# A change to a kernel

A Trainium2 kernel in raw Bass. Each change is traced through the code before it is run; then its result is given, and at the end why.

## The inputs

From the reference program:

~~~python
kernel_name = 'mk_decoder_preln_d4_seqx_r8_0f6668'
~~~

The reference program's inputs, by name, type and shape:

~~~text
x: float32 [64, 64, 128]
ctx_1024: float32 [64, 64, 128]
L0_attn_Wq: float32 [128, 128]
L0_attn_Wk: float32 [128, 128]
L0_attn_Wv: float32 [128, 128]
L0_attn_Wo: float32 [128, 128]
L0_attn_lq1: float32 [8]
L0_attn_lk1: float32 [8]
L0_attn_lq2: float32 [8]
L0_attn_lk2: float32 [8]
L0_attn_ln_g: float32 [16]
L0_attn_ln_b: float32 [16]
L0_ffn_q_node_w: float32 [15, 128]
L0_ffn_q_node_b: float32 [15]
L0_ffn_q_w1: float32 [16, 128, 64]
L0_ffn_q_b1: float32 [16, 64]
L0_ffn_q_w2: float32 [16, 64, 128]
L0_ffn_q_b2: float32 [16, 128]
L0_ffn_k_node_w: float32 [15, 128]
L0_ffn_k_node_b: float32 [15]
L0_ffn_k_w1: float32 [16, 128, 64]
L0_ffn_k_b1: float32 [16, 64]
L0_ffn_k_w2: float32 [16, 64, 128]
L0_ffn_k_b2: float32 [16, 128]
L0_ffn_v_node_w: float32 [15, 128]
L0_ffn_v_node_b: float32 [15]
L0_ffn_v_w1: float32 [16, 128, 64]
L0_ffn_v_b1: float32 [16, 64]
L0_ffn_v_w2: float32 [16, 64, 128]
L0_ffn_v_b2: float32 [16, 128]
L1_attn_Wqkv: float32 [128, 384]
L1_attn_bqkv: float32 [384]
L1_attn_Wout: float32 [128, 128]
L1_attn_bout: float32 [128]
L1_xattn_q_w: float32 [128, 128]
L1_xattn_k_w: float32 [128, 128]
L1_xattn_norm_w: float32 [128]
L1_xattn_gate_w: float32 [128, 128]
L1_xattn_gate_b: float32 [128]
L1_ffn_gate_w: float32 [128, 8]
L1_ffn_gate_b: float32 [8]
L1_ffn_sh_w1: float32 [128, 512]
L1_ffn_sh_b1: float32 [512]
L1_ffn_sh_w2: float32 [512, 128]
L1_ffn_sh_b2: float32 [128]
L1_ffn_ew1: float32 [8, 128, 512]
L1_ffn_eb1: float32 [8, 512]
L1_ffn_ew2: float32 [8, 512, 128]
L1_ffn_eb2: float32 [8, 128]
L2_attn_attention_mask: int32 [4, 512]
L2_attn_Wq: float32 [128, 128]
L2_attn_bq: float32 [128]
L2_attn_Wqa: float32 [128, 128]
L2_attn_bqa: float32 [128]
L2_attn_Wk: float32 [128, 128]
L2_attn_bk: float32 [128]
L2_attn_Wka: float32 [128, 128]
L2_attn_bka: float32 [128]
L2_attn_Wv: float32 [128, 128]
L2_attn_bv: float32 [128]
L2_attn_gamma: float32 [128]
L2_attn_beta: float32 [128]
L2_xattn_wq: float32 [128, 128]
L2_xattn_bq: float32 [128]
L2_xattn_wk: float32 [128, 128]
L2_xattn_bk: float32 [128]
L2_xattn_wv: float32 [128, 128]
L2_xattn_bv: float32 [128]
L2_xattn_wo: float32 [128, 128]
L2_xattn_bo: float32 [128]
L2_ffn_W1: float32 [512, 128]
L2_ffn_b1: float32 [512]
L2_ffn_W2: float32 [128, 512]
L2_ffn_b2: float32 [128]
L3_attn_Wq: float32 [128, 128]
L3_attn_bq: float32 [128]
L3_attn_Wk: float32 [128, 128]
L3_attn_bk: float32 [128]
L3_attn_Wv: float32 [128, 128]
L3_attn_bv: float32 [128]
L3_attn_Wo: float32 [128, 128]
L3_attn_bo: float32 [128]
L3_attn_gamma: float32 [128]
L3_attn_beta: float32 [128]
L3_attn_rel_bias: float32 [16, 32, 32]
L3_xattn_wq: float32 [4, 32, 32]
L3_xattn_wk: float32 [4, 32, 32]
L3_xattn_wv: float32 [4, 32, 32]
L3_xattn_bq: float32 [128]
L3_xattn_bk: float32 [128]
L3_xattn_bv: float32 [128]
L3_ffn_wr: float32 [8, 128]
L3_ffn_w1: float32 [8, 128, 512]
L3_ffn_b1: float32 [8, 512]
L3_ffn_w2: float32 [8, 512, 128]
L3_ffn_b2: float32 [8, 128]
~~~

## The kernel

This version passes the check below. Parts that the changes do not touch are left out, as marked.

~~~python
from contextlib import ExitStack
import concourse.bass as bass
from concourse import mybir
F32 = mybir.dt.float32
BF16 = mybir.dt.bfloat16
ALU = mybir.AluOpType
ACT = mybir.ActivationFunctionType
AX = mybir.AxisListType
P = 128
NB, SL = 64, 64
NT = NB * SL // P
GT = 4
NG = NT // GT
# ... lines 14 to 28 left out
        self.sem, self.per = sem, per
    def after(self, g, k=None):
        return g * self.per + (self.per if k is None else k)
class Chain:
    def __init__(self, sem, per):
        self.sem, self.per, self.k, self.base = sem, per, 0, 0
# ... lines 35 to 44 left out
        self.sem, self.k, self.dyn = sem, 0, 0
# ... lines 46 to 167 left out
            act.wait_ge(loaded.sem, 32)
            act.dma_start(k.f0w[:, 0:1024], d["f0_w1"]).then_inc(k.f0_in, 16)
            act.dma_start(k.f0w[:, 3072:4096], d["f0_w2"]).then_inc(k.f0_in, 16)
        @block.gpsimd
        def _(pool):
            pool.memset(k.neghalf[:, :], -0.5)
    ph.close()
class Router:
    AHEAD = 2
    def __init__(self, nc, k, d, tag, shared):
        E, BT, NBAT = 8, 8, NT // 8
        self.k, self.d, self.tag, self.shared = k, d, tag, shared
        self.E, self.BT, self.NBAT, self.W = E, BT, NBAT, BT * E
        self.ph = ph = Phase(nc, tag + "r")
        self.router, self.rb = ph.sb("router", [P, E]), ph.sb("rb", [P, E])
        self.trif, self.tri, self.ones = ph.sb("trif", [P, P]), ph.sb("tri", [P, P], BF16), ph.sb("ones", [P, P], BF16)
        self.rev, self.first, self.ids = ph.sb("rev", [P, E]), ph.sb("first", [P, E]), ph.sb("ids", [P, 2, NT])
        self.stats, self.mv = ph.sb("stats", [P, BT, 6]), ph.sb("mv", [P, NT, 2])
        self.var, self.rstd = ph.sb("var", [P, NT]), ph.sb("rstd", [P, NT])
        self.nmr = ph.sb("nmr", [P, NT])
        self.lg, self.eq = ph.sb("lg", [P, 2, BT, E]), ph.sb("eq", [P, 2, BT, E])
        self.oh, self.at = ph.sb("oh", [P, 2, BT, E]), ph.sb("at", [P, 2, BT, E])
        self.sel, self.v0 = ph.sb("sel", [P, BT, E], BF16), ph.sb("v0", [P, BT, E])
        self.cnt, self.before = ph.sb("cnt", [P, NBAT, E]), ph.sb("before", [P, NBAT + 1, BT, E], BF16)
        self.top, self.key = ph.sb("top", [P, 2, NT]), ph.sb("key", [P, 2, NT])
        self.gap, self.e2, self.den = ph.sb("gap", [P, NT]), ph.sb("e2", [P, NT]), ph.sb("den", [P, NT])
        self.slotf, self.slot = ph.sb("slotf", [P, 2, NT]), ph.sb("slot", [P, 2, NT], mybir.dt.uint32)
        HALF = self.AHEAD * BT
        self.HALF, self.half_cols = HALF, 2 * HALF * RW
        if shared:
            self.pr, self.pe_ = None, ph.sb("pe", [P, BT, E])
            self.payA = ph.sb("pay", [P, self.half_cols])[:, :]
            self.xTall = k.f0w[:, 0:NB * SL].rearrange("p (g n) -> p g n", n=512)
        else:
            self.payA = k.f0w[:, 0:self.half_cols]
            xT = ph.sb("xT", [P, 2, 512])
            self.xTall = xT[:, :, :]
        self.payB = None
        c = ph.counter
        self.setup_in, self.late_in, self.ones_made, self.tri_made = c("setup_in"), c("late_in"), c("ones_made"), c("tri_made")
        self.links = ph.links("dve_links")
        self.var_ready, self.rstd_ready = c("var_ready"), c("rstd_ready")
        self.nmr_ready = c("nmr_ready")
        self.xn_ready, self.copied, self.padded = c("xn_ready"), c("copied"), c("padded")
        self.x_turned, self.xT_ready, self.logits = c("x_turned", 2), c("xT_ready", 2), c("logits")
        self.picked, self.placed, self.gap_ready, self.e2_ready = c("picked"), c("placed"), c("gap_ready"), c("e2_ready")
        self.logits_taken, self.places_taken = c("logits_taken"), c("places_taken")
        self.slot_ready, self.scattered = c("slot_ready"), c("scattered", 16)
    def banks(self, turned, logits, places):
        self.turned, self.LG, self.places = turned, logits, places
    def pay(self, b):
        flat_pay = self.payA if b < self.AHEAD else self.payB
        lo = self.BT * (b % self.AHEAD)
        return flat_pay.rearrange("p (c t n) -> p c t n", c=2, n=RW)[:, :, lo:lo + self.BT, :]
    def span(self, b):
        return slice(self.BT * b, self.BT * b + self.BT)
    def load(self, sp):
        d, tag = self.d, self.tag
        sp.dma_start(self.router[:, :], d[f"{tag}_router"]).then_inc(self.setup_in.sem, 16)
        sp.dma_start(self.rb[:, :], d[f"{tag}_rb"]).then_inc(self.setup_in.sem, 16)
        sp.dma_start(self.rev[:, :], d["rev"]).then_inc(self.setup_in.sem, 16)
        sp.dma_start(self.trif[:, :], d["tri_all"]).then_inc(self.setup_in.sem, 16)
        sp.dma_start(self.first[:, :], d["first"]).then_inc(self.late_in.sem, 16)
        sp.dma_start(self.ids[:, :, :], d["ids"].rearrange("p (c t) -> p c t", c=2)).then_inc(self.late_in.sem, 16)
    def prepare(self, pool):
        pool.memset(self.ones[:, :], 1.0)
        pool.memset(self.before[:, 0, :, :], 0.0).then_inc(self.ones_made.sem, 1)
        self.pad(pool, self.payA)
    def pad(self, pool, cols):
        pool.memset(cols.rearrange("p (s n) -> p s n", n=RW)[:, :, P + 2:RW], 0.0).then_inc(self.padded.sem, 1)
    def root(self, pool, b):
        s = self.span(b)
        pool.wait_ge(self.var_ready.sem, self.var_ready.after(b))
        pool.tensor_tensor(self.rstd[:, s], self.var[:, s], self.k.neghalf[:, 0:self.BT], ALU.pow).then_inc(self.rstd_ready.sem, 1)
    def scatter(self, pool, b, choices=(0, 1)):
        k, tag = self.k, self.tag
        if b == 0:
            pool.wait_ge(k.slots_in[tag], k.slots_loads[tag])
        pool.wait_ge(self.padded.sem, 1 if b < self.AHEAD else 2)
        pool.wait_ge(self.slot_ready.sem, self.slot_ready.after(b))
# ... lines 248 to 253 stand in the diff
    def link(self, v, ins, fill=None):
        ins.then_inc(self.links.sem, 1)
        self.links.k += 1
        if fill is not None:
            fill()
        v.wait_ge(self.links.sem, self.links.k)
    def begin(self, v):
        v.wait_ge(self.setup_in.sem, 64)
        v.tensor_copy(self.tri[:, :], self.trif[:, :]).then_inc(self.tri_made.sem, 1)
    def norm_stats(self, v, b):
        k, s = self.k, self.span(b)
        for j in range(self.BT):
            last = v.bn_stats(self.stats[:, j, :], k.x[:, self.BT * b + j, :])
        self.link(v, last)
        for j in range(self.BT):
            last = v.bn_aggr(self.mv[:, self.BT * b + j, :], self.stats[:, j, :])
        self.link(v, last)
        v.tensor_scalar(self.var[:, s], self.mv[:, s, 1], LN_EPS, None, ALU.add).then_inc(self.var_ready.sem, 1)
    def scale(self, v, b, j):
        if b >= self.NBAT:
            return
        if j == 0:
            v.wait_ge(self.rstd_ready.sem, self.rstd_ready.after(b))
        t = self.BT * b + j
        ins = v.tensor_scalar(self.pay(b)[:, 0, j, 0:P], self.k.x[:, t, :], self.mv[:, t, 0:1], self.rstd[:, t:t + 1], ALU.subtract, ALU.mult)
        if j == self.BT - 1:
            ins.then_inc(self.xn_ready.sem, 1)
    def shift_mean(self, v, b):
        s = self.span(b)
        v.wait_ge(self.rstd_ready.sem, self.rstd_ready.after(b))
        v.scalar_tensor_tensor(self.nmr[:, s], self.mv[:, s, 0], -1.0, self.rstd[:, s], ALU.mult, ALU.mult).then_inc(self.nmr_ready.sem, 1)
    def scale_on(self, act, b, half):
        act.wait_ge(self.nmr_ready.sem, self.nmr_ready.after(b))
        for j in range(4 * half, 4 * half + 4):
            t = self.BT * b + j
            ins = act.activation(self.pay(b)[:, 0, j, 0:P], self.k.x[:, t, :], ACT.Identity, bias=self.nmr[:, t:t + 1], scale=self.rstd[:, t:t + 1])
        if half:
            ins.then_inc(self.xn_ready.sem, 1)
    def take_logits(self, v, b, fill):
        lg, s, shape = self.lg, self.span(b), [P, self.BT, self.E]
        if b:
            v.wait_ge(self.slot_ready.sem, self.slot_ready.after(b - 1))
        v.wait_ge(self.logits.sem, self.logits.after(b))
        ins = v.tensor_tensor(lg[:, 0, :, :], self.LG[:, 0:self.W].rearrange("p (t e) -> p t e", e=self.E), bc(self.rb[:, :], 1, shape), ALU.add)
        ins.then_inc(self.logits_taken.sem, 1)
        v.wait_ge(self.logits_taken.sem, self.logits_taken.after(b))
        self.link(v, v.tensor_reduce(self.top[:, 0, s], lg[:, 0, :, :], AX.X, ALU.max), lambda: fill(0))
        if self.shared:
            v.tensor_tensor(self.pe_[:, :, :], lg[:, 0, :, :], bc(self.top[:, 0, s], 2, shape), ALU.subtract).then_inc(self.gap_ready.sem, 1)
            fill(1)
    def make_shares(self, v, b, fill):
        lg, pe_, s, shape = self.lg, self.pe_, self.span(b), [P, self.BT, self.E]
        v.wait_ge(self.e2_ready.sem, self.e2_ready.after(b))
        self.link(v, v.tensor_reduce(self.den[:, s], pe_[:, :, :], AX.X, ALU.add), lambda: fill(2))
        self.link(v, v.reciprocal(self.den[:, s], self.den[:, s]), lambda: fill(3))
        self.link(v, v.tensor_tensor(lg[:, 0, :, :], pe_[:, :, :], bc(self.den[:, s], 2, shape), ALU.mult))
        self.link(v, v.tensor_reduce(self.top[:, 0, s], lg[:, 0, :, :], AX.X, ALU.max))
    def pick(self, v, b, fill):
        lg, eq, oh, top, key = self.lg, self.eq, self.oh, self.top, self.key
        s, shape = self.span(b), [P, self.BT, self.E]
        for c in range(2):
            if c:
                self.link(v, v.tensor_reduce(top[:, 1, s], lg[:, 1, :, :], AX.X, ALU.max), lambda: fill(4))
                if not self.shared:
                    v.tensor_tensor(self.gap[:, s], top[:, 1, s], top[:, 0, s], ALU.subtract).then_inc(self.gap_ready.sem, 1)
            early = not self.shared and c == 0
            self.link(v, v.tensor_tensor(eq[:, c, :, :], lg[:, c, :, :], bc(top[:, c, s], 2, shape), ALU.is_equal),
                      lambda: fill(1 if early else 5) if early or c else None)
            self.link(v, v.tensor_tensor(eq[:, c, :, :], eq[:, c, :, :], bc(self.rev[:, :], 1, shape), ALU.mult),
                      lambda: fill(2 if early else 6) if early or c else None)
            self.link(v, v.tensor_reduce(key[:, c, s], eq[:, c, :, :], AX.X, ALU.max),
                      lambda: fill(3 if early else 7) if early or c else None)
            self.link(v, v.tensor_tensor(oh[:, c, :, :], eq[:, c, :, :], bc(key[:, c, s], 2, shape), ALU.is_equal))
            if c == 0:
                self.link(v, v.scalar_tensor_tensor(lg[:, 1, :, :], oh[:, 0, :, :], -3.0e38, lg[:, 0, :, :], ALU.mult, ALU.add))
        v.tensor_tensor(self.sel[:, :, :], oh[:, 0, :, :], oh[:, 1, :, :], ALU.add).then_inc(self.picked.sem, 1)
    def weigh(self, v, b):
        top, den, s, shape, pay = self.top, self.den, self.span(b), [P, self.BT, self.E], self.pay(b)
        v.wait_ge(self.late_in.sem, 32)
        for c in range(2):
# ... lines 334 to 412 left out
def attention(nc, k, d, tag, q, kk, vv, o=None, kv="self", width=8, qb=None, kb=None, vb=None,
# ... lines 414 to 490 left out
    with block:
# ... lines 492 to 571 left out
        def _(v):
# ... lines 573 to 742 left out
            for i in range(NS):
# ... lines 744 to 753 left out
                elif i:
# ... lines 755 to 764 left out
                elif i + 1 < NS:
# ... lines 766 to 895 left out
        def _(pe):
# ... lines 897 to 968 left out
            def early(g, t):
# ... lines 970 to 976 left out
                if t == 2 and not diff and g + 2 < NG:
                    if g and finishing:
                        turn_x(g + 2, (x_updated.sem, x_updated.after(g - 1)))
                    elif cross:
# ... lines 981 to 1327 left out
                    turn_memory(g + 1)
                project_memory(g)
            pe.wait_ge(followed.sem, SL)
            pe.wait_ge(staged.sem, staged.after(NG - 1))
            for a in range(2):
                for c in range(2):
                    last = pe.matmul(bounds[64 * c:64 * c + 64, a, :], C[:, a:a + SL], k.ident[0:NB, c:NB:2], start=True, stop=True)
            last.then_inc(limits.sem, 1)
            for g in range(NG):
                align(g)
    ph.close()
def trees(nc, k, d, tag):
    ph = Phase(nc, tag)
    NC, LV, LH = 8, 16, 64
    BT, NBAT = 8, NT // 8
    NTL = NT + LV - 1
    NQ = (NTL + 3) // 4
    RW_, RXS = 16, 5
    SCALE = float(P) ** -0.5
    WR = d["f0_leaf"].shape[1]
    nodes, nodeb = ph.sb("nodes", [P, 45]), ph.sb("nodeb", [P, 45])
    b1, b2 = ph.sb("b1", [P, NC]), ph.sb("b2", [32, P])
    leaf = ph.sb("leaf", [32, NC, P], mybir.dt.uint16)
    tri, ones = ph.sb("tri", [P, P], BF16), ph.sb("ones", [P, P], BF16)
    trif = ph.sb("trif", [P, P])
    lim, jt = ph.sb("lim", [P, NT]), ph.sb("jt", [P, NTL])
    stats, mv = ph.sb("stats", [P, NT, 6]), ph.sb("mv", [P, NT, 2])
    var, rstd, nmr = ph.sb("var", [P, NT]), ph.sb("rstd", [P, NT]), ph.sb("nmr", [P, NT])
    xn = ph.sb("xn", [P, NT, P])
    got_v = xn
    sc = ph.sb("sc", [P, BT * 3, 15])
    gy, gn = ph.sb("gy", [P, BT * 3, 15]), ph.sb("gn", [P, BT * 3, 15])
    s1, s2, s3 = ph.sb("s1", [P, BT * 3, 2]), ph.sb("s2", [P, BT * 3, 4]), ph.sb("s3", [P, BT, 3, 8])
    selq, selkv = ph.sb("selq", [P, NBAT, BT, 32]), ph.sb("selkv", [P, NT, 2, LV], BF16)
    cnt, before = ph.sb("cnt", [P, 2 * LV]), ph.sb("before", [P, NBAT + 1, BT, 2 * LV], BF16)
    places = ph.sb("places", [P, NT, 2, LV])
    total, tiles = ph.sb("total", [P, 2 * LV]), ph.sb("tiles", [P, 2, LV])
    ends, base, zz = ph.sb("ends", [P, 2, LV]), ph.sb("base", [P, 2, LV]), ph.sb("zz", [P, LV])
    more, past = ph.sb("more", [P, 2 * LV, NT], BF16), ph.sb("past", [P, 2, NTL, LV], BF16)
    who, table = ph.sb("who", [P, 2, NTL]), ph.sb("table", [P, 2, NTL], mybir.dt.int32)
    slotf, slot = ph.sb("slotf", [P, 2, NT]), ph.sb("slot", [P, 2, NT], mybir.dt.uint32)
    selneg = ph.sb("selneg", [32, NG, GN], BF16)
    h = ph.sb("h", [P, 2, GN])
    xs, xsT = ph.sb("xs", [P, RXS, 4, P]), ph.sb("xsT", [P, 2, GN])
    wt = ph.sb("wt", [P, RW_, WR])
    hs, ys = ph.sb("hs", [LH + 1, 2, GN]), ph.sb("ys", [P, 2, 4, P])
    got_k = ph.sb("got_k", [P, 2, GT, P])
    e, mx, rs = ph.sb("e", [P, GT, SL]), ph.sb("mx", [P, GT]), ph.sb("rs", [P, NG, GT])
    ebd = ph.sb("ebd", [P, 2, GT, P])
    qT = k.moe[:, 0:NB * SL].rearrange("p (g n) -> p g n", g=NG)
    kT = k.moe[:, NB * SL:2 * NB * SL].rearrange("p (g n) -> p g n", g=NG)
    selT, eT = kT[0:32, :, :], qT
    w1 = k.f0w[:, 0:1024].rearrange("p (c n) -> p c n", c=NC)
    w2 = k.f0w[:, 3072:4096].rearrange("p (c n) -> p c n", c=NC)
    H, Y, PJ, SC = ph.ps("H", [P, 2, 512]), ph.ps("Y", [P, 512]), ph.ps("PJ", [P, 512]), ph.ps("SC", [P, 512])
    XT, HS, YS = ph.ps("XT", [P, 512]), ph.ps("HS", [P, 512]), ph.ps("YS", [P, 512])
    slots, out_rows = k.leaf_slots, k.leaf_out
    def xT(g):
        lo = 1024 + 512 * g if g < 4 else 4096 + 512 * (g - 4)
        return k.f0w[:, lo:lo + 512]
    def turned(g):
        return (PJ[:, :], Y[:, :], H[:, 0, :], H[:, 1, :])[g % 4]
    def quad(j):
        return min(4, NTL - 4 * j)
    setup_in, ones_made, cleared, consts = ph.counter("setup_in"), ph.counter("ones_made"), ph.counter("cleared"), ph.counter("consts")
    var_ready, rstd_ready, nmr_ready, xn_ready = (ph.counter(n) for n in ("var_ready", "rstd_ready", "nmr_ready", "xn_ready"))
    x_turned, xT_ready, node_scores, scored = (ph.counter(n) for n in ("x_turned", "xT_ready", "node_scores", "scored"))
    sel_ready, sel_turned, selT_ready, selneg_ready = (ph.counter(n) for n in ("sel_ready", "sel_turned", "selT_ready", "selneg_ready"))
    before_ready, placed, places_taken, counted = (ph.counter(n) for n in ("before_ready", "placed", "places_taken", "counted"))
    table_ready, slot_ready, scattered = ph.counter("table_ready"), ph.counter("slot_ready"), [ph.counter(f"scattered{r}", 16) for r in range(2)]
    hidden, h_ready, tree_out, q_taken = ph.counter("hidden"), ph.counter("h_ready"), ph.counter("tree_out"), ph.counter("q_taken")
    wt_in = [ph.counter(f"wt_in{i}", 16) for i in range(RW_)]
    xs_in = [ph.counter(f"xs_in{i}", 16) for i in range(RXS)]
    xs_turned, xsT_ready, hs_out, hs_ready = (ph.counter(n) for n in ("xs_turned", "xsT_ready", "hs_out", "hs_ready"))
    ys_out, ys_ready = ph.counter("ys_out"), ph.counter("ys_ready")
    stored = [ph.counter(f"stored{i}", 16) for i in range(2)]
    k_in = [ph.counter(f"k_in{i}", 16 * GT) for i in range(2)]
    v_in = [ph.counter(f"v_in{g}", 16 * GT) for g in range(NG)]
    k_turned, kT_ready, scores, shifted, weights = (ph.counter(n) for n in ("k_turned", "kT_ready", "scores", "shifted", "weights"))
    w_turned, wT_ready, sums, values, x_updated = (ph.counter(n) for n in ("w_turned", "wT_ready", "sums", "values", "x_updated"))
    links = ph.links("dve_links")
    W = BT * 2 * LV
    NM = NG * NC
    ROWS_FROM = 23
    LAST = NM - ROWS_FROM + 5
    leaves_at = {8: 1, 14: 2, 20: 3}
    keys_at = {max(16 + 2 * g, 8 * g - 15): g for g in range(NG)}
    scores_at = {25 + 2 * g if g < NG - 1 else 42: g for g in range(NG)}
    weights_at = {27 + 2 * g if g < NG - 1 else 44: g for g in range(NG)}
    values_at = {31 + 2 * g: g for g in range(NG)}
    rows_at = lambda m: 0 <= m < 2 * NQ
    tiles_of = lambda m: range(NTL * (m // NQ) + 4 * (m % NQ), NTL * (m // NQ) + 4 * (m % NQ) + quad(m % NQ))
    slices = lambda b: slice(BT * b, BT * b + BT)
    with nc.Block() as block:
        @block.sync
        def _(sp):
            for dst, src in ((nodes[:, :], d["f0_nodes"]), (nodeb[:, :], d["f0_nodeb"]), (b1[:, :], d["f0_b1"][:, 0:NC]),
                             (b2[:, :], d["f0_b2"][0:32, 0:P]), (flat(leaf[:, :, :]), d["leaf"][0:32, 0:NC * P]),
                             (trif[:, :], d["tri_all"]), (lim[:, :], d["lim128"]), (jt[:, :], d["jt47"])):
                sp.dma_start(dst, src).then_inc(setup_in.sem, 16)
            def load_weights(n):
                r, i = n // NTL, n % NTL
                if n >= RW_:
                    sp.wait_ge(ys_out.sem, ys_out.after((n - RW_) // NTL * NQ + (n - RW_) % NTL // 4))
                at = sp.value_load(table[0:1, r, i:i + 1], min_val=0, max_val=(2 * LV - 1) * P)
                sp.dma_start(wt[:, n % RW_, :], d["f0_leaf"][bass.ds(at, P), :]).then_inc(wt_in[n % RW_].sem, 16)
            def load_slots(m):
                r, j = m // NQ, m % NQ
                if m >= RXS:
                    sp.wait_ge(xs_turned.sem, xs_turned.after(m - RXS))
                src = slots[r][4 * P * j:4 * P * j + P * quad(j), :].rearrange("(a p) c -> p a c", p=P)
                sp.dma_start(xs[:, m % RXS, 0:quad(j), :], src).then_inc(xs_in[m % RXS].sem, 16)
            def store_rows(m):
                r, j = m // NQ, m % NQ
                sp.wait_ge(ys_ready.sem, ys_ready.after(m))
                dst = out_rows[r][4 * P * j:4 * P * j + P * quad(j), :].rearrange("(a p) c -> p a c", p=P)
                sp.dma_start(dst, ys[:, m % 2, 0:quad(j), :]).then_inc(stored[m % 2].sem, 16)
            sp.wait_ge(table_ready.sem, 1)
            for m in range(4):
                for n in tiles_of(m):
                    load_weights(n)
            sp.wait_ge(scattered[0].sem, scattered[0].after(NT - 1))
            for m in range(RXS):
                load_slots(m)
            for m in range(2 * NQ):
                store_rows(m)
                if m + RXS == NQ:
                    sp.wait_ge(scattered[1].sem, scattered[1].after(NT - 1))
                if rows_at(m + RXS):
                    load_slots(m + RXS)
                if rows_at(m + 4):
                    for n in tiles_of(m + 4):
                        load_weights(n)
        @block.gpsimd
        def _(pool):
            pool.memset(ones[:, :], 1.0)
            pool.memset(before[:, 0, :, :], 0.0).then_inc(ones_made.sem, 1)
            pool.memset(zz[:, :], 0.0)
            pool.memset(selq[:, :, :, :].rearrange("p u t n -> p (u t n)"), 0.0).then_inc(consts.sem, 1)
            pool.wait_ge(consts.sem, 1)
            pool.memset(hs[LH:LH + 1, :, :], 1.0).then_inc(consts.sem, 1)
            pool.wait_ge(consts.sem, 2)
            pool.memset(ebd[:, :, :, :].rearrange("p u t n -> p (u t n)"), 0.0).then_inc(cleared.sem, 1)
            def root(b):
                pool.wait_ge(var_ready.sem, var_ready.after(b))
                pool.tensor_tensor(rstd[:, slices(b)], var[:, slices(b)], k.neghalf[:, 0:BT], ALU.pow).then_inc(rstd_ready.sem, 1)
            for b in range(NBAT):
                root(b)
            pool.wait_ge(k.leaf_in, 64)
# ... lines 1477 to 1482 stand in the diff
                if g == 0:
                    pool.wait_ge(stored[0].sem, 16 * (NQ // 2))
                    pool.wait_ge(stored[1].sem, 16 * (NQ // 2))
                if g >= 2:
                    pool.wait_ge(k_turned.sem, k_turned.after(g - 2))
                for t in range(GT):
                    pool.indirect_dma_start(out=got_k[:, g % 2, t, :], out_offset=None, in_=out_rows[0][:, :],
                                            in_offset=bass.IndirectOffsetOnAxis(ap=slot[:, 0, GT * g + t:GT * g + t + 1], axis=0))\
                        .then_inc(k_in[g % 2].sem, 16)
            pool.wait_ge(stored[0].sem, 16 * NQ)
# ... lines 1493 to 1498 stand in the diff
        @block.vector
        def _(v):
            def link(ins):
                links.link(v, ins)
            def norm(b):
                for t in range(BT * b, BT * b + BT):
                    last = v.bn_stats(stats[:, t, :], k.x[:, t, :])
                link(last)
                for t in range(BT * b, BT * b + BT):
                    last = v.bn_aggr(mv[:, t, :], stats[:, t, :])
                link(last)
                v.tensor_scalar(var[:, slices(b)], mv[:, slices(b), 1], LN_EPS, None, ALU.add).then_inc(var_ready.sem, 1)
            def shift_mean(b):
                v.wait_ge(rstd_ready.sem, rstd_ready.after(b))
                v.scalar_tensor_tensor(nmr[:, slices(b)], mv[:, slices(b), 0], -1.0, rstd[:, slices(b)], ALU.mult, ALU.mult).then_inc(nmr_ready.sem, 1)
            def decide(b):
                v.wait_ge(node_scores.sem, node_scores.after(b))
                v.tensor_tensor(sc[:, :, :].rearrange("p (t r) n -> p t (r n)", r=3), SC[:, 0:BT * 45].rearrange("p (t n) -> p t n", t=BT),
                                bc(nodeb[:, :], 1, [P, BT, 45]), ALU.add).then_inc(scored.sem, 1)
                v.wait_ge(scored.sem, scored.after(b))
                v.tensor_scalar(gy[:, :, :], sc[:, :, :], 0.0, None, ALU.is_ge)
                link(v.tensor_scalar(gn[:, :, :], sc[:, :, :], 0.0, None, ALU.is_lt))
            def split(n, src, dst):
                w = 2 << n
                v.tensor_tensor(dst[:, :, 0:2 * w:2], src[:, :, :], gn[:, :, w - 1:2 * w - 1], ALU.mult)
                return v.tensor_tensor(dst[:, :, 1:2 * w:2], src[:, :, :], gy[:, :, w - 1:2 * w - 1], ALU.mult)
            def levels(b):
                v.tensor_copy(s1[:, :, 0:1], gn[:, :, 0:1])
                link(v.tensor_copy(s1[:, :, 1:2], gy[:, :, 0:1]))
                link(split(0, s1, s2))
                link(split(1, s2, s3[:, :, :, :].rearrange("p t r n -> p (t r) n")))
                for a, g in enumerate((gn, gy)):
                    gv = g[:, :, 7:15].rearrange("p (t r) n -> p t r n", r=3)
                    v.tensor_tensor(selkv[:, slices(b), :, a:LV:2], s3[:, :, 1:3, :], gv[:, :, 1:3, :], ALU.mult)
                    last = v.tensor_tensor(selq[:, b, :, a:LV:2], s3[:, :, 0, :], gv[:, :, 0, :], ALU.mult)
                last.then_inc(sel_ready.sem, 1)
                v.wait_ge(sel_ready.sem, sel_ready.after(b))
            def count(b):
                link(v.tensor_reduce(cnt[:, :], selkv[:, slices(b), :, :].rearrange("p t r l -> p (r l) t"), AX.X, ALU.add))
                v.tensor_tensor(before[:, b + 1, :, :], before[:, b, :, :], bc(cnt[:, :], 1, [P, BT, 2 * LV]), ALU.add).then_inc(before_ready.sem, 1)
            def take_places(b):
                v.wait_ge(placed.sem, placed.after(b))
                v.tensor_copy(places[:, slices(b), :, :].rearrange("p t r l -> p (t r l)"), YS[:, 0:W]).then_inc(places_taken.sem, 1)
            def lay_tiles():
                v.wait_ge(counted.sem, 1)
                link(v.tensor_copy(total[:, :], SC[:, 0:2 * LV]))
                shape = [P, 2 * LV, NT]
                link(v.tensor_tensor(more[:, :, :], bc(total[:, :], 2, shape), bc(lim[:, :], 1, shape), ALU.is_gt))
                link(v.tensor_reduce(tiles[:, :, :].rearrange("p r l -> p (r l)"), more[:, :, :], AX.X, ALU.add))
                for r in range(2):
                    last = v.tensor_tensor_scan(ends[:, r, :], tiles[:, r, :], zz[:, :], 0.0, ALU.add, ALU.add)
                link(last)
                link(v.tensor_tensor(base[:, :, :], ends[:, :, :], tiles[:, :, :], ALU.subtract))
                link(v.tensor_scalar(base[:, :, :], base[:, :, :], float(P), -1.0, ALU.mult, ALU.add))
            def give_slots(r):
                shape = [P, NT, LV]
                link(v.tensor_tensor(places[:, :, r, :], places[:, :, r, :], bc(base[:, r, :], 1, shape), ALU.add))
                link(v.tensor_tensor(places[:, :, r, :], places[:, :, r, :], selkv[:, :, r, :], ALU.mult))
                link(v.tensor_reduce(slotf[:, r, :], places[:, :, r, :], AX.X, ALU.add))
                v.tensor_copy(slot[:, r, :], slotf[:, r, :]).then_inc(slot_ready.sem, 1)
            def make_table():
                for r in range(2):
                    shape = [P, NTL, LV]
                    last = v.tensor_tensor(past[:, r, :, :], bc(ends[:, r, :], 1, shape), bc(jt[:, :], 2, shape), ALU.is_le)
                link(last)
                for r in range(2):
                    last = v.tensor_reduce(who[:, r, :], past[:, r, :, :], AX.X, ALU.add)
                link(last)
                for r in range(2):
                    last = v.tensor_scalar(who[:, r, :], who[:, r, :], float(LV - 1), float(LV * r), ALU.min, ALU.add)
                link(last)
                v.tensor_scalar(table[:, :, :], who[:, :, :], float(P), None, ALU.mult).then_inc(table_ready.sem, 1)
            def negate(g):
                v.wait_ge(selT_ready.sem, selT_ready.after(g))
                v.tensor_scalar(selneg[:, g, :], selT[:, g, :], 1.0, -NEG, ALU.subtract, ALU.mult).then_inc(selneg_ready.sem, 1)
            def take_rows(m):
                n = P * quad(m % NQ)
                v.wait_ge(xs_turned.sem, xs_turned.after(m))
                if m >= 2:
                    v.wait_ge(hs_out.sem, hs_out.after(m - 2))
# ... lines 1579 to 1630 left out
            for i in range(LAST + 2):
# ... lines 1632 to 1642 left out
        def _(act):
# ... lines 1644 to 1693 left out
            for m in range(LAST + ROWS_FROM + 1):
                i = m - ROWS_FROM
                if m + 1 < NM:
# ... lines 1697 to 1699 left out
                if m < NM and m % NC == NC - 1:
# ... lines 1701 to 1712 left out
        def _(pe):
# ... lines 1714 to 1793 left out
            def turn_k(g):
                pe.wait_ge(k_in[g % 2].sem, k_in[g % 2].after(g // 2))
# ... lines 1796 to 1819 left out
            def weigh(g):
                pe.wait_ge(v_in[g].sem, 16 * GT)
# ... lines 1822 to 1824 left out
                elif g:
# ... lines 1826 to 1848 left out
            for m in range(LAST + ROWS_FROM + 1):
                i = m - ROWS_FROM
                if m + 1 < NM:
# ... lines 1852 to 1854 left out
                if m < NM:
# ... lines 1856 to 2537 left out
def routed(nc, k, d, tag, shared, store=None):
# ... lines 2539 to 2541 left out
    BT, NBAT = 4, NT // 4
# ... lines 2543 to 2564 left out
    cnt, before = ph.sb("cnt", [P, NBAT, E]), ph.sb("before", [P, NBAT + 1, BT, E])
# ... lines 2566 to 2598 left out
    slot_ready, scattered = ph.counter("slot_ready"), ph.counter("scattered", 16)
# ... lines 2600 to 2611 left out
    n_late = 16 * (5 if shared else 4)
    W = BT * E
    def sent_after(i):
        return 16 * sum(n for j, (_, _, n) in enumerate(groups) if j % RY == i % RY and j <= i)
    def weights(i):
        if not shared:
            e = groups[i][0]
            return w1[:, e, :], w2[:, e, :, :], b1[:, F * e:F * e + F], b2r[:, e, :]
        return parts(wt[:, i % RWT, :])
    def parts(w):
        return w[:, 0:512], w[:, 512:1024].rearrange("p (c n) -> p c n", c=F), w[:, 1024:1024 + F], w[:, 1024 + F:1024 + F + P]
    def hid(i, c, n):
        return H[:, c, 0:P * n]
    with nc.Block() as block:
        @block.sync
        def _(sp):
            sp.dma_start(router[:, :], d[f"{tag}_router"]).then_inc(setup_in.sem, 16)
            sp.dma_start(rb[:, :], d[f"{tag}_rb"]).then_inc(setup_in.sem, 16)
            sp.dma_start(rev[:, :], d["rev"]).then_inc(setup_in.sem, 16)
            sp.dma_start(tri[:, :], d["tri_all"]).then_inc(setup_in.sem, 16)
            sp.dma_start(first[:, :], d["first"]).then_inc(late_in.sem, 16)
            sp.dma_start(ids[:, :, :], d["ids"].rearrange("p (c t) -> p c t", c=2)).then_inc(late_in.sem, 16)
            if shared:
                sp.dma_start(sh, d["f1_sh"]).then_inc(late_in.sem, 16)
                sp.dma_start(m256[:, :], d["m256"]).then_inc(late_in.sem, 16)
                sp.dma_start(jt[:, :], d["jt"]).then_inc(late_in.sem, 16)
            else:
                sp.dma_start(b1[:, :], d[f"{tag}_b1"]).then_inc(late_in.sem, 16)
                sp.dma_start(b2r[:, :, :], d[f"{tag}_b2r"].rearrange("p (e n) -> p e n", e=E)).then_inc(late_in.sem, 16)
            def load_weights(i):
                if i >= RWT:
                    sp.wait_ge(y_taken.sem, y_taken.after(i - RWT))
                at_w = sp.value_load(table[0:1, 1, i:i + 1], min_val=0, max_val=(E - 1) * P)
                sp.dma_start(wt[:, i % RWT, :], d["f1_ew"][bass.ds(at_w, P), :]).then_inc(wt_in[i % RWT].sem, 16)
            def load_slots(i):
                e, lo, n = groups[i]
                if shared:
                    at_x = sp.value_load(table[0:1, 0, i:i + 1], min_val=0, max_val=E * NB * SL)
                    src = slots[bass.ds(at_x, BLK), :]
                else:
                    src = slots[NB * SL * e + P * lo:NB * SL * e + P * (lo + n), :]
                if i >= RX:
                    sp.wait_ge(ys_ready.sem, ys_ready.after(i - RX))
                sp.dma_start(xs[:, i % RX, 0:n, :], src.rearrange("(j p) c -> p j c", p=P)).then_inc(xs_in[i % RX].sem, 16)
            if shared:
                sp.wait_ge(table_ready.sem, 1)
                for i in range(RWT):
                    load_weights(i)
            sp.wait_ge(scattered.sem, scattered.after(2 * NT - 1))
            for i in range(NGR):
                load_slots(i)
                if shared and i >= RWT:
                    load_weights(i)
            for r in range(RY):
                sp.wait_ge(sent[r].sem, 16 * sent_by[r])
            src = back[0:2 * NB * SL, :].rearrange("(b t p c) n -> b p t (c n)", b=NBAT, p=P, c=2)
            for b in range(NBAT):
                sp.dma_start(got[:, BT * b:BT * b + BT, :], src[b]).then_inc(back_in[b].sem, 16)
            if store is not None:
                dst = store.rearrange("(b t p) d -> b p t d", b=NBAT, p=P)
                for b in range(NBAT):
                    sp.wait_ge(x_added.sem, x_added.after(b))
                    sp.dma_start(dst[b], k.x[:, BT * b:BT * b + BT, :]).then_inc(stored.sem, 16)
                sp.wait_ge(stored.sem, 16 * NBAT)
        @block.gpsimd
        def _(pool):
            pool.memset(ones[:, :], 1.0)
            pool.memset(before[:, 0, :, :], 0.0).then_inc(ones_made.sem, 1)
            pool.memset(payf[:, :].rearrange("p (s n) -> p s n", n=RW)[:, :, P + 2:RW], 0.0).then_inc(padded.sem, 1)
            pool.wait_ge(padded.sem, 1)
            def root(b):
                s = slice(BT * b, BT * b + BT)
                pool.wait_ge(var_ready.sem, var_ready.after(b))
                pool.tensor_tensor(rstd[:, s], var[:, s], k.neghalf[:, 0:BT], ALU.pow).then_inc(rstd_ready.sem, 1)
            root(0)
            root(1)
            root(2)
            pool.wait_ge(k.slots_in[tag], k.slots_loads[tag])
            for b in range(NBAT):
                pool.wait_ge(slot_ready.sem, slot_ready.after(b))
# ... lines 2692 to 2697 stand in the diff
                    root(b + 3)
            for i, (e, lo, n) in enumerate(groups):
                pool.wait_ge(ys_ready.sem, ys_ready.after(i))
                for t in range(n):
                    pool.indirect_dma_start(out=back[:, :], out_offset=bass.IndirectOffsetOnAxis(ap=row[:, i % RR, t:t + 1], axis=0),
                                            in_=ys[:, i % RY, t, :], in_offset=None).then_inc(sent[i % RY].sem, 16)
        @block.vector
        def _(v):
            def link(ins, fill=None):
                ins.then_inc(links.sem, 1)
                links.k += 1
                if fill is not None:
                    fill()
                v.wait_ge(links.sem, links.k)
            def norm_stats(b):
                for t in range(BT * b, BT * b + BT):
                    last = v.bn_stats(stats[:, t, :], k.x[:, t, :])
                link(last)
                for t in range(BT * b, BT * b + BT):
                    last = v.bn_aggr(mv[:, t, :], stats[:, t, :])
                link(last)
                s = slice(BT * b, BT * b + BT)
                v.tensor_scalar(var[:, s], mv[:, s, 1], LN_EPS, None, ALU.add).then_inc(var_ready.sem, 1)
            def scale(b, j):
                if b >= NBAT or j >= BT:
                    return
                if j == 0:
                    v.wait_ge(rstd_ready.sem, rstd_ready.after(b))
                t = BT * b + j
                ins = v.tensor_scalar(pay[:, 0, t, 0:P], k.x[:, t, :], mv[:, t, 0:1], rstd[:, t:t + 1], ALU.subtract, ALU.mult)
                if j == BT - 1:
                    ins.then_inc(xn_ready.sem, 1)
            def choose(b):
                s = slice(BT * b, BT * b + BT)
                shape = [P, BT, E]
                rank = pr if shared else lg[:, 0, :, :]
                v.wait_ge(logits.sem, logits.after(b))
                ins = v.tensor_tensor(lg[:, 0, s, :], LG[:, 0:W].rearrange("p (t e) -> p t e", e=E), bc(rb[:, :], 1, shape), ALU.add)
                ins.then_inc(logits_taken.sem, 1)
                v.wait_ge(logits_taken.sem, logits_taken.after(b))
                link(v.tensor_reduce(top[:, 0, s], lg[:, 0, s, :], AX.X, ALU.max), lambda: scale(b + 1, 0))
                if shared:
                    v.tensor_tensor(pe_[:, s, :], lg[:, 0, s, :], bc(top[:, 0, s], 2, shape), ALU.subtract).then_inc(gap_ready.sem, 1)
                    scale(b + 1, 1)
                    v.wait_ge(e2_ready.sem, e2_ready.after(b))
                    link(v.tensor_reduce(den[:, s], pe_[:, s, :], AX.X, ALU.add), lambda: scale(b + 1, 2))
                    link(v.reciprocal(den[:, s], den[:, s]), lambda: scale(b + 1, 3))
                    link(v.tensor_tensor(lg[:, 0, s, :], pe_[:, s, :], bc(den[:, s], 2, shape), ALU.mult))
                    link(v.tensor_reduce(top[:, 0, s], lg[:, 0, s, :], AX.X, ALU.max))
                for c in range(2):
                    if c:
                        link(v.tensor_reduce(top[:, 1, s], lg[:, 1, s, :], AX.X, ALU.max), lambda: scale(b + 1, 4))
                        if not shared:
                            v.tensor_tensor(gap[:, s], top[:, 1, s], top[:, 0, s], ALU.subtract).then_inc(gap_ready.sem, 1)
                    early = not shared and c == 0
                    link(v.tensor_tensor(eq[:, c, s, :], lg[:, c, s, :], bc(top[:, c, s], 2, shape), ALU.is_equal),
                         lambda: scale(b + 1, 1 if early else 5) if early or c else None)
                    link(v.tensor_tensor(eq[:, c, s, :], eq[:, c, s, :], bc(rev[:, :], 1, shape), ALU.mult),
                         lambda: scale(b + 1, 2 if early else 6) if early or c else None)
                    link(v.tensor_reduce(key[:, c, s], eq[:, c, s, :], AX.X, ALU.max),
                         lambda: scale(b + 1, 3 if early else 7) if early or c else None)
                    link(v.tensor_tensor(oh[:, c, s, :], eq[:, c, s, :], bc(key[:, c, s], 2, shape), ALU.is_equal))
                    if c == 0:
                        link(v.scalar_tensor_tensor(lg[:, 1, s, :], oh[:, 0, s, :], -3.0e38, lg[:, 0, s, :], ALU.mult, ALU.add))
                v.tensor_tensor(sel[:, s, :], oh[:, 0, s, :], oh[:, 1, s, :], ALU.add).then_inc(picked.sem, 1)
                v.wait_ge(late_in.sem, n_late)
                for c in range(2):
                    v.tensor_copy(pay[:, c, s, P], ids[:, c, s])
                if shared:
                    link(v.tensor_tensor(den[:, s], top[:, 0, s], top[:, 1, s], ALU.add), lambda: v.wait_ge(picked.sem, picked.after(b)))
                    link(v.tensor_scalar(den[:, s], den[:, s], 1e-9, None, ALU.add))
                else:
                    v.wait_ge(e2_ready.sem, e2_ready.after(b))
                    link(v.tensor_scalar(den[:, s], e2[:, s], 1.0, None, ALU.add), lambda: v.wait_ge(picked.sem, picked.after(b)))
                link(v.tensor_reduce(cnt[:, b, :], sel[:, s, :].rearrange("p t e -> p e t"), AX.X, ALU.add))
                v.tensor_tensor(before[:, b + 1, :, :], before[:, b, :, :], bc(cnt[:, b, :], 1, shape), ALU.add).then_inc(ones_made.sem, 1)
                if shared:
                    link(v.reciprocal(den[:, s], den[:, s]))
                    for c in range(2):
                        v.tensor_tensor(pay[:, c, s, P + 1], top[:, c, s], den[:, s], ALU.mult)
# ... lines 2778 to 2915 left out
        def _(pe):
# ... lines 2917 to 2964 left out
            for b in range(NBAT):
# ... lines 2966 to 2970 left out
                elif shared:
# ... lines 2972 to 2998 left out
            def yield_out(i):
# ... lines 3000 to 3003 left out
                elif shared:
# ... lines 3005 to 3023 left out
def mixture(nc, k, d, tag, shared, r, store=None):
# ... lines 3025 to 3027 left out
    BT, NBAT = 8, NT // 8
# ... lines 3029 to 3064 left out
    slot_ready, scattered = r.slot_ready, r.scattered
# ... lines 3066 to 3092 left out
    with nc.Block() as block:
        @block.sync
        def _(sp):
# ... lines 3096 to 3120 left out
            sp.wait_ge(scattered.sem, scattered.after(2 * NT - 1))
# ... lines 3122 to 3278 left out
        def _(pe):
# ... lines 3280 to 3345 left out
            def yield_out(i):
# ... lines 3347 to 3350 left out
                elif shared:
# ... lines 3352 to 3558 left out
~~~

## The check

Each version is built for the chip and then run in the instruction-level simulator with its race detector on. The run must end, and the outputs must be finite and agree with the reference within bounds. A version can fail by a data race, a semaphore race, a deadlock, NaN or inf, wrong values, a read of memory that it has not written, or a refusal by the build. The simulator fills memory that was never written with NaN and refuses most reads of bytes that still belong to an earlier tile.

## Change 1, to the kernel above

~~~diff
--- before.py
+++ after.py
@@ -248,6 +248,9 @@
         pool.wait_ge(self.copied.sem, self.copied.after(b))
         for c in choices:
             for j in range(self.BT):
+                n = self.BT * (2 * b + c) + j
+                if n >= 2:
+                    pool.wait_ge(self.scattered.sem, self.scattered.after(n - 2))
                 at = self.slot[:, c, self.BT * b + j:self.BT * b + j + 1]
                 pool.indirect_dma_start(out=k.slots[tag][:, :], out_offset=bass.IndirectOffsetOnAxis(ap=at, axis=0),
                                         in_=self.pay(b)[:, c, j, :], in_offset=None).then_inc(self.scattered.sem, 16)
@@ -1477,6 +1480,10 @@
             for r in range(2):
                 pool.wait_ge(slot_ready.sem, slot_ready.after(r))
                 for t in range(NT):
+                    if t >= 2:
+                        pool.wait_ge(scattered[r].sem, scattered[r].after(t - 2))
+                    elif r:
+                        pool.wait_ge(scattered[0].sem, scattered[0].after(NT - 2 + t))
                     pool.indirect_dma_start(out=slots[r][:, :], out_offset=bass.IndirectOffsetOnAxis(ap=slot[:, r, t:t + 1], axis=0),
                                             in_=xn[:, t, :], in_offset=None).then_inc(scattered[r].sem, 16)
             for g in range(NG):
@@ -1493,6 +1500,10 @@
             pool.wait_ge(stored[1].sem, 16 * NQ)
             for g in range(NG):
                 for t in range(GT):
+                    if t >= 2:
+                        pool.wait_ge(v_in[g].sem, 16 * (t - 1))
+                    elif g:
+                        pool.wait_ge(v_in[g - 1].sem, 16 * (GT - 1 + t))
                     pool.indirect_dma_start(out=got_v[:, GT * g + t, :], out_offset=None, in_=out_rows[1][:, :],
                                             in_offset=bass.IndirectOffsetOnAxis(ap=slot[:, 1, GT * g + t:GT * g + t + 1], axis=0))\
                         .then_inc(v_in[g].sem, 16)
@@ -2692,6 +2703,9 @@
                 pool.wait_ge(copied.sem, copied.after(b))
                 for c in range(2):
                     for t in range(BT * b, BT * b + BT):
+                        n = BT * (2 * b + c) + t - BT * b
+                        if n >= 2:
+                            pool.wait_ge(scattered.sem, scattered.after(n - 2))
                         pool.indirect_dma_start(out=slots[:, :], out_offset=bass.IndirectOffsetOnAxis(ap=slot[:, c, t:t + 1], axis=0),
                                                 in_=pay[:, c, t, :], in_offset=None).then_inc(scattered.sem, 16)
                 if b + 3 < NBAT:
~~~

### Trace

1. The hunks, in diff order:
- Hunk 1, `Router.scatter`: adds `n = self.BT * (2 * b + c) + j` and a Pool wait on `scattered` for `n >= 2`.
- Hunk 2, `trees`, scatter of `xn` into `slots[r]`: adds Pool waits on `scattered[r]`, or on `scattered[0]` for the first two trips of `r = 1`.
- Hunk 3, `trees`, gather into `got_v`: adds Pool waits on `v_in[g]` or `v_in[g - 1]`.
- Hunk 4, `routed`: adds `n = BT * (2 * b + c) + t - BT * b` and a Pool wait on `scattered`.
No buffer, shape, index or PSUM bank changes. Every added instruction is a Pool wait.

2. Constants: NB·SL = 4096, so NT = 4096/128 = 32, GT = 4, NG = 8. `after(g)` returns `g * self.per + self.per`. For `ph.counter("scattered", 16)`, `per` is 16, so `after(n - 2)` = 16(n − 1).

3. Hunk 4 by hand, with BT = 4 in `routed`.
- b = 0, c = 0, t = 0..3 gives n = 0..3. c = 1 gives n = 4..7. b = 1, c = 0, t = 4 gives n = 4·2 + 4 − 4 = 8.
- The last trip is b = 7, c = 1, t = 31: n = 4·15 + 31 − 28 = 63.
- So n is the running issue number, and before issue n exactly n DMAs have been issued on this semaphore.
- n = 2 waits for 16, n = 3 for 32, n = 8 for 112, n = 63 for 992.

4. Can a wait in hunk 4 never be met? At issue n, DMAs 0..n−1 will bring 16n, and the wait asks 16(n − 1). These DMAs depend on nothing later on Pool, so the value is reached. The final `sp.wait_ge(scattered.sem, scattered.after(2 * NT - 1))` asks 16·64 = 1024 and the 64 scatters still supply it. No deadlock arises here.

5. Which increments meet the wait? At n = 3 the wait asks 32. Issued so far are DMAs 0, 1 and 2, bringing up to 48. The earlier wait at n = 2 asked 16 while DMAs 0 and 1 were both in flight.
- That 16 can be all of DMA 0, all of DMA 1, or a mixture such as 9 + 7.
- The Trainium skill's DMA page states that a DMA's semaphore counts up to 16 engines finishing independently, and that two DMAs in flight on one semaphore let a wait for the earlier one pass on the later one's increments; it asks for one semaphore per in-flight slot.
- Issue order on the one Pool queue does not close this: the same page says completion is not ordered between two DMAs, even on the same engine.
- So the wait at n = 2 can be met by different increments, on the first batch, and each later wait likewise.

6. Is there a line between DMA 0 and DMA 1 that orders them? For n = 0 and n = 1 the guard `if n >= 2` adds nothing, and the inner loop holds only `pool.indirect_dma_start(...)`. Nothing stands between them. At n = 2 two are certainly permitted in flight. The finding holds on every schedule that lets them overlap, and nothing excludes that.

7. Does the printed base already wait like this? A check of its DMA waits:
- `setup_in` in the Router waits 64, which is all four loads; `first` and `ids` have their own `late_in`, waited at 32.
- `scattered` is waited only at the full count, 2·NT DMAs or NT per `r`.
- `k_in[g % 2]` is waited after all GT of a round, and round g + 2 starts only after `k_turned.after(g - 2)` for its own trip, which follows that wait in `turn_k`.
- `v_in[g]` is waited at `16 * GT`, all four.
- `wt_in`, `xs_in` and `stored` have one semaphore per slot.
- The half-way wait `16 * (NQ // 2)` on `stored[0]` and `stored[1]` would be the counterexample if several stores of one parity were in flight. The reuse of `ys[:, m % 2]` presumably holds them to one, but the lines that write `ys` are left out.
Thus the printed waits otherwise take whole groups or one DMA at a time; the new ones are of a different kind.

8. Hunk 1, BT = 8: b = 0, c = 0 gives n = 0..7; c = 1 gives 8..15; b = 1 starts at 16; b = 3, c = 1, j = 7 gives 63. With the default `choices=(0, 1)` this is the issue number. A call with `choices` out of that order would break the count, but the callers are left out, so no deadlock is claimed. The wait at n = 2 again asks 16 with two DMAs of 16 in flight: the same fault.

9. Hunk 2: r = 0, t = 2 asks `scattered[0].after(0)` = 16 with 32 on the way; t = 31 asks 16·30 = 480 with 496 on the way. For r = 1, t = 0 it asks `after(30)` = 496 with 512 on the way; t = 1 asks `after(31)` = 512, the full count and well defined. r = 1, t = 2 asks 16 of `scattered[1]` with two in flight. The full-count case is sound; the others are ambiguous.

10. Hunk 3: g = 0, t = 2 asks 16·1 = 16 of `v_in[0]` with two issued; t = 3 asks 32 with three issued. g = 1, t = 0 asks 16·3 = 48 of `v_in[0]` with 64 possible; t = 1 asks 64, the full count. g = 7, t = 3 asks 32. All reachable, the partial ones ambiguous.

11. Do the new waits damage data? The scatters write different rows, as before, and no read is moved ahead of a write. The consumers keep their full-count waits: `scattered.after(2 * NT - 1)`, `scattered[r].after(NT - 1)`, and `16 * GT` on `v_in[g]`. So values stay right and no memory race follows; the Pool program order only gets slower. A later `root(b + 3)` in `routed` is delayed, not blocked, since `var_ready` does not wait on Pool's later work.

12. Weighing: no deadlock, data race or wrong value follows from the printed lines. What remains is a wait for a partial total of a semaphore that two unordered DMAs raise, repeated at all four places. Since the race detector watches semaphores, the forecast is a semaphore race, first at whichever scatter runs with n = 2. The doubt is whether the detector treats DMAs on one Pool queue as ordered; the Trainium skill gives no support for that order.

Verdict before the run: it fails with a semaphore race (chance of passing: 17 in 100).

### Result

The version failed with a semaphore race.

~~~text
SemaphoreRace: Pool (I-5753) waits for semaphore $131 f0_scattered0 >= 16, which can be met by Pool (I-5747) (incremented it to 16) and also by Pool (I-5750) (incremented it to 32): on hardware the wait may pass after either.
~~~

## Trying a fix

Step 9 found this fault: `f0_scattered0` is `scattered[0]`, I-5753 waits for 16 at `t = 2`, and I-5747 and I-5750 are the first two scatters. A repair must wait for everything issued while allowing two in flight. Steps 5, 8 and 10 name the other places.

~~~diff
--- before.py
+++ after.py
@@ -204,4 +204,5 @@
             self.xTall = xT[:, :, :]
         self.payB = None
+        self.issued = 0
         c = ph.counter
         self.setup_in, self.late_in, self.ones_made, self.tri_made = c("setup_in"), c("late_in"), c("ones_made"), c("tri_made")
@@ -249,7 +250,7 @@
         for c in choices:
             for j in range(self.BT):
-                n = self.BT * (2 * b + c) + j
-                if n >= 2:
-                    pool.wait_ge(self.scattered.sem, self.scattered.after(n - 2))
+                if self.issued and self.issued % 2 == 0:
+                    pool.wait_ge(self.scattered.sem, self.scattered.after(self.issued - 1))
+                self.issued += 1
                 at = self.slot[:, c, self.BT * b + j:self.BT * b + j + 1]
                 pool.indirect_dma_start(out=k.slots[tag][:, :], out_offset=bass.IndirectOffsetOnAxis(ap=at, axis=0),
@@ -1481,8 +1482,8 @@
                 pool.wait_ge(slot_ready.sem, slot_ready.after(r))
                 for t in range(NT):
-                    if t >= 2:
-                        pool.wait_ge(scattered[r].sem, scattered[r].after(t - 2))
-                    elif r:
-                        pool.wait_ge(scattered[0].sem, scattered[0].after(NT - 2 + t))
+                    if t and t % 2 == 0:
+                        pool.wait_ge(scattered[r].sem, scattered[r].after(t - 1))
+                    elif r and t == 0:
+                        pool.wait_ge(scattered[0].sem, scattered[0].after(NT - 1))
                     pool.indirect_dma_start(out=slots[r][:, :], out_offset=bass.IndirectOffsetOnAxis(ap=slot[:, r, t:t + 1], axis=0),
                                             in_=xn[:, t, :], in_offset=None).then_inc(scattered[r].sem, 16)
@@ -1501,8 +1502,8 @@
             for g in range(NG):
                 for t in range(GT):
-                    if t >= 2:
-                        pool.wait_ge(v_in[g].sem, 16 * (t - 1))
-                    elif g:
-                        pool.wait_ge(v_in[g - 1].sem, 16 * (GT - 1 + t))
+                    if t and t % 2 == 0:
+                        pool.wait_ge(v_in[g].sem, 16 * t)
+                    elif g and t == 0:
+                        pool.wait_ge(v_in[g - 1].sem, 16 * GT)
                     pool.indirect_dma_start(out=got_v[:, GT * g + t, :], out_offset=None, in_=out_rows[1][:, :],
                                             in_offset=bass.IndirectOffsetOnAxis(ap=slot[:, 1, GT * g + t:GT * g + t + 1], axis=0))\
@@ -2705,6 +2706,6 @@
                     for t in range(BT * b, BT * b + BT):
                         n = BT * (2 * b + c) + t - BT * b
-                        if n >= 2:
-                            pool.wait_ge(scattered.sem, scattered.after(n - 2))
+                        if n and n % 2 == 0:
+                            pool.wait_ge(scattered.sem, scattered.after(n - 1))
                         pool.indirect_dma_start(out=slots[:, :], out_offset=bass.IndirectOffsetOnAxis(ap=slot[:, c, t:t + 1], axis=0),
                                                 in_=pay[:, c, t, :], in_offset=None).then_inc(scattered.sem, 16)
~~~

Before each even-numbered issue Pool now waits for 16 times the number already issued, so every counted increment is required and later ones follow the wait. At most two of these DMAs remain in flight. In `Router.scatter` the count follows the calls, whatever order the left-out callers use. The remaining risk is a left-out issuer on `scattered`, or another fault behind the first message; both look unlikely, since the final totals are unchanged. Chance of passing: 92 in 100.

The patched version passed the check.

The run confirms that the five edits pass together; it was not run on a chip, and no hunk was tested alone. They cure the fault and keep the limit of two, but Pool now drains each pair, so the overlap of a new DMA with the one just before it is lost at even issues. "A repair must wait for everything issued" is too strong: alternating semaphores would also do. The gathers into `got_k`, up to eight in flight, stay outside the limit.

## Why change 1 failed

The deciding rule is in the message, and the Trainium skill's DMA page agrees: two DMAs in flight on one semaphore can fill each other's count. Before the change, the printed waits on the scatters asked only for their full total, which no proper subset of them could reach. On a chip an early pass would only let another scatter or gather start sooner, possibly as a third in flight; the consumers still wait for full counts, so the printed code shows no harm to values.

The trace in hindsight. Steps 5, 6 and 9 hold and decide the case.

Step 7 is loose in "round g + 2 starts only after `k_turned.after(g - 2)`": trip g waits for that, so round g + 2 waits for `k_turned.after(g)`. Its line that `stored` has one semaphore per slot holds in `trees` only: `routed` has a single `stored`, waited at its full total, `16 * NBAT`.

Steps 7 and 8 left the `ys` writers and the `scatter` callers open. The patched version avoids the second question by counting issues in `self.issued`. Step 11's claim about `var_ready` partly rests on left-out lines.

The result settles the doubt in step 12 for this wait: the checker does not take the increments of two DMAs in flight on one Pool queue as landing in order. It also settles the place, which step 12 left open: the `trees` scatter at t = 2. In the patched version each of the four places waits only for a full total of what has been issued on the semaphore.

To carry over. When a change adds a throttling wait on a semaphore that several DMAs in flight share, ask which increments could meet it. A wait for the full total issued so far, or a separate semaphore per DMA in flight, identifies what has landed. A smaller total is also sound when every increment that it does not count is ordered after the wait, or after the increments that it counts; here DMA 1 was ordered after neither.
